# Two-layer transformer tower with product-key experts and gated mixture of experts

A Trainium2 kernel in raw Bass, and a series of changes to it. Each change is traced through the code, then its result is given.

Event and value rows are gathered, combined with an embedded number and carried as h for four sequences of 512 tokens through two attention blocks, a product-key expert layer and a gated mixture of experts. Each attention runs 32 units per sequence, eight heads by four token tiles: PE writes logits, DVE takes the row maximum, ACT the exponential, Pool the normalisation, PE the transposes and the product with v. The transposed exponentials are stored as a high part copied by ACT and a low part subtracted by DVE, both read from the same PSUM bank. Every engine runs its own instruction stream, and counted semaphores such as a.ex, a.nr, a.tr, a.hi, a.lo and a.pv order the streams and guard the rotating buffers and the eight PSUM banks.

## The inputs

The reference program's inputs, by name, type and shape:

~~~text
x: int32 [4, 512]
itok_BS_0_4999: int32 [4, 512]
fside_BS_numeric_value: float32 [4, 512]
mask_BS_i1_0: int32 [4, 512]
L0_tok_event_table: float32 [5000, 128]
L0_tok_value_table: float32 [1250, 128]
L0_tok_w1: float32 [1, 64]
L0_tok_b1: float32 [64]
L0_tok_w2: float32 [64, 128]
L0_tok_b2: float32 [128]
L0_attn_Wq: float32 [128, 128]
L0_attn_bq: float32 [128]
L0_attn_Wk: float32 [128, 128]
L0_attn_bk: float32 [128]
L0_attn_Wv: float32 [128, 128]
L0_attn_bv: float32 [128]
L0_attn_Wo: float32 [128, 128]
L0_attn_bo: float32 [128]
L0_ffn_Wq: float32 [128, 1024]
L0_ffn_bq: float32 [1024]
L0_ffn_keys: float32 [8, 2, 64, 64]
L0_ffn_w_down: float32 [4096, 128]
L0_ffn_w_up: float32 [4096, 128]
L1_attn_w_q: float32 [128, 512]
L1_attn_w_k: float32 [128, 512]
L1_attn_w_v: float32 [128, 512]
L1_attn_w_out: float32 [512, 128]
L1_attn_b_out: float32 [128]
L1_ffn_gate_weight: float32 [128, 16]
L1_ffn_w1: float32 [16, 128, 128]
L1_ffn_b1: float32 [16, 128]
L1_ffn_w2: float32 [16, 128, 128]
L1_ffn_b2: float32 [16, 128]
~~~

## The kernel

This version passes the check below. Parts that the changes do not touch are left out, as marked.

~~~python
import concourse.bass as bass
from concourse import mybir
from contextlib import ExitStack
def tower(nc, x_idx, val_idx, num_rows, mask_idx, event_table, value_table, tok_w1, tok_b1, tok_w2b2,
          a0_wqkv, a0_bqkv, a0_wo, a0_bo, pk_wqT, pk_bq, pk_keys, pk_down, pk_up,
          a1_wq, a1_wk, a1_wv, a1_wo, a1_bo, moe_gate, moe_w1, moe_b1, moe_w2, moe_b2, out):
    F32, F16, F32R = mybir.dt.float32, mybir.dt.float16, mybir.dt.float32r
    I32, U32, U16 = mybir.dt.int32, mybir.dt.uint32, mybir.dt.uint16
    ALU, ACT, AX = mybir.AluOpType, mybir.ActivationFunctionType, mybir.AxisListType
    ds = bass.ds
    P = 128
    B, S, D = 4, 512, 128
    TPB = S // P
    NT = B * TPB
    EPS = 1e-5
    HD = tok_w1.shape[0]
    H = 8
    UNITS = H * TPB
    DH0 = D // H
    AUG = 32
    HPG = P // AUG
    DH1 = 64
    NK, TOP = 64, 8
    HK = H * TOP
    NU, NV = 128, 32
    HALF = P // 2
    GT = 16
    GP = HALF // GT
    T2 = HALF // 2
    P_UNIT = 1024.0
    NG = NV // 4
    IG = 4
    NE, CAP = 16, S // 16 * 2
    EP = 32
    EMB = (0, 4, 5, 6)
    VD, VP = GP - 1, GP + 1
    LOGITS = (0, 1, 6)
    KEY_BANKS = (1, 2, 3, 0)
    FIRST_QKV = (4, 5, 6, 7)
    DRAIN_QKV = (7, 6, 0, 1)
    EARLY_GATHERS = 13
    KT_EARLY = 4
    GATED = 10
    with ExitStack() as ctx:
        def sb(name, shape, dt=F32):
            return ctx.enter_context(nc.sbuf_tensor(name, shape, dt))
        def sem(name):
            return ctx.enter_context(nc.semaphore(name))
        bank = [ctx.enter_context(nc.psum_tensor(f"bank{i}", [P, 512], F32))[:, :] for i in range(2)]
        quad = ctx.enter_context(nc.psum_tensor("quad", [P, 4, 512], F32))
        bank += [quad[:, i, :] for i in range(4)]
        bank += [ctx.enter_context(nc.psum_tensor(f"bank{i}", [P, 512], F32))[:, :] for i in (6, 7)]
# ... lines 53 to 58 left out
        def h_tile(t):
            return h[:, ds(t * D, D)]
# ... lines 61 to 83 left out
        class Scope:
            def __init__(self):
                self.stack = ExitStack()
            def sb(self, name, shape, dt=F32):
                return self.stack.enter_context(nc.sbuf_tensor(name, shape, dt))
            def close(self):
                self.stack.close()
# ... lines 91 to 158 left out
        def half(q):
            return slice(q * UNITS // 2, (q + 1) * UNITS // 2)
        def weigh_args(t, c, k, weights):
            tok = slice(c * GT + k * GT // 2, c * GT + (k + 1) * GT // 2)
            return (vals.rearrange("p v (q t) -> p v q t", q=2)[:, :, :, tok],
                    relu_in_t[:, t % 2].rearrange("p v (q t) -> p v q t", q=2)[:, :, :, tok],
                    weights.rearrange("p (t q v) -> p v q t", q=2, v=NV), ALU.mult)
        def xnT_tile(t):
            return xnT[:, (t % TPB) * P:(t % TPB + 1) * P]
        sD = Scope()
        mD = AttentionMemory("a1", sD, 2)
        oT1 = sD.sb("oT1", [P, H, S])
        wo1 = sD.sb("wo1", [P, H, D])
        wq1 = wd_t[:, 0:512]
        QP = H // 2
        NP1 = QP + H + TPB
        wk1 = wd_t[:, 1024:2048]
        wv1 = wd_t[:, 2048:2560]
        sD.close()
        sE = Scope()
        w1_flat = wu_t[:, 0:NE * P]
        w2_flat = wu_t[:, NE * P:NE * (P + D)]
# ... lines 181 to 203 left out
            def __init__(self, n):
                self.var = sem(n + "_var_ready")
                self.rstd = sem(n + "_rstd_ready")
                self.xn = sem(n + "_xn_ready")
                self.ps = sem(n + "_xnT_in_psum")
                self.sb = sem(n + "_xnT_in_sbuf")
        lnB, lnC, lnD, lnE = LN("lnB"), LN("lnC"), LN("lnD"), LN("lnE")
        class ATT:
            def __init__(self, n, mem, oT, group, scale):
                self.mem, self.oT, self.group, self.scale = mem, oT, group, scale
                self.groups = H // group
# ... lines 215 to 240 left out
        z_sum, z_rec, ext_step, one_v_rdy = sem("z_summed"), sem("z_reciprocal"), sem("one_of_eight_steps"), sem("one_v_ready")
        uvpT_ps, uvpT_sb, onehot = sem("uvpT_in_psum"), sem("uvpT_in_sbuf"), sem("onehot_ready")
        g_ps, g_cp, vals_rdy, vals_pool = sem("g_in_psum"), sem("g_copied"), sem("vals_ready"), sem("vals_by_pool")
        in_ps, relu_rdy = sem("inner_in_psum"), sem("relu_ready")
        ffn_ps, ffn_add = sem("ffn_in_psum"), sem("ffn_added")
        lg_ps, lg_exp_in, lg_exp, aff_rdy = sem("gate_in_psum"), sem("gate_exp_in"), sem("gate_exp"), sem("aff_ready")
        affT_ps, affT_sb, gT_rdy, gN_ps, gN_rdy = sem("affT_in_psum"), sem("affT_in_sbuf"), sem("gT_ready"), sem("gN_in_psum"), sem("gN_ready")
        hid_ps, hid_sb, y_ps, y_add, b2_ps = sem("hid_in_psum"), sem("hid_ready"), sem("y_in_psum"), sem("y_added"), sem("b2_in_psum")
        seq_done = sem("sequence_done")
        y0_sb, ld_wo1 = sem("y0_in_sbuf"), sem("ld_wo1")
        block = ctx.enter_context(nc.Block())
        @block.sync
        def _(sp):
            sp.dma_start(idx_e[:], x_idx).then_inc(ld_idx, 16)
            sp.dma_start(idx_v[:], val_idx).then_inc(ld_idx, 16)
            sp.dma_start(mask_i[:], mask_idx).then_inc(ld_tok, 16)
            sp.dma_start(num_b, num_rows.partition_broadcast(HD)).then_inc(ld_tok, 16)
            sp.dma_start(w1c[:], tok_w1).then_inc(ld_tok, 16)
            sp.dma_start(b1c[:], tok_b1).then_inc(ld_tok, 16)
            sp.dma_start(w2b2[:], tok_w2b2).then_inc(ld_tok, 16)
            sp.dma_start(bo0[:], a0_bo).then_inc(ld_a0, 16)
            sp.dma_start(bo1[:], a1_bo).then_inc(ld_a1, 16)
            sp.dma_start(gate_w[:], moe_gate).then_inc(ld_moe, 16)
            sp.dma_start(b1e[:], moe_b1).then_inc(ld_moe, 16)
            sp.dma_start(bq_s[:], pk_bq).then_inc(ld_pk, 16)
            sp.dma_start(b2e[:], moe_b2).then_inc(ld_moe, 16)
            sp.dma_start(wqkv0[:], a0_wqkv).then_inc(ld_a0, 16)
            sp.dma_start(bqkv0[:], a0_bqkv.partition_broadcast(P)).then_inc(ld_a0, 16)
            sp.dma_start(wo0[:], a0_wo.rearrange("p (g d) -> p g d", g=H // HPG)).then_inc(ld_a0, 16)
            sp.dma_start(wqT_s, pk_wqT.rearrange("p (h d) -> p h d", h=H)).then_inc(ld_pk, 16)
            sp.dma_start(keys_s, pk_keys.rearrange("p (h d) -> p h d", h=H)).then_inc(ld_pk, 16)
            sp.wait_ge(h_ready, B)
            sp.dma_start(wd_t[:], pk_down).then_inc(ld_exp, 16)
            sp.dma_start(wu_t[:], pk_up).then_inc(ld_exp, 16)
            sp.wait_ge(relu_rdy, NT * NV // IG)
            sp.dma_start(wq1, a1_wq).then_inc(ld_a1, 16)
            sp.dma_start(wk1, a1_wk).then_inc(ld_a1, 16)
            sp.dma_start(wv1, a1_wv).then_inc(ld_a1, 16)
            sp.wait_ge(ffn_add, NT)
            sp.dma_start(wo1[:], a1_wo.rearrange("p (h d) -> p h d", h=H)).then_inc(ld_wo1, 16)
            sp.dma_start(w1_flat, moe_w1).then_inc(ld_moe, 16)
            sp.dma_start(w2_flat, moe_w2).then_inc(ld_moe, 16)
            for n, b in enumerate((1, 2, 3, 0)):
                sp.wait_ge(seq_done, n + 1)
                sp.dma_start(out[b].rearrange("(j p) d -> p j d", p=P),
                             h[:, b * S:(b + 1) * S].rearrange("p (j d) -> p j d", j=TPB)).then_inc(out_dma, 16)
            sp.wait_ge(out_dma, 16 * B)
        @block.gpsimd
        def _(pool):
# ... lines 290 to 296 left out
            def gather(first, stop):
                for n in range(first, stop):
                    t, (rows, idx, table) = n // 2, ((ev_rows, idx_e, event_table), (vv_rows, idx_v, value_table))[n % 2]
                    nc.gpsimd.indirect_dma_start(
                        out=rows[:, t * D:(t + 1) * D], out_offset=None, in_=table,
                        in_offset=bass.IndirectOffsetOnAxis(ap=idx[:, t:t + 1].bitcast(U32), axis=0)).then_inc(gath[t // TPB], 16)
            pool.wait_ge(ld_idx, 32)
            gather(0, EARLY_GATHERS)
            def rstd_step(ln, i, n):
                pool.wait_ge(ln.var, i + 1)
                nc.gpsimd.tensor_tensor(rstd[:, 0:n], veps[:, 0:n], mhalf[:, 0:n], ALU.pow).then_inc(ln.rstd, 1)
            def normalise(a, b, early_ln=None):
                m = a.mem
                for s in range(UNITS):
                    if early_ln is not None and s == UNITS - 7:
                        rstd_step(early_ln, b + 1, TPB)
                    pool.wait_ge(a.rc, b * UNITS + s + 1)
                    if s >= 3:
                        pool.wait_ge(a.tr, b * UNITS + s - 2)
                    nc.gpsimd.tensor_tensor(m.en[:, s % 3, :], m.e[:, s % 3, :],
                                            m.rrec[:, s % 4:s % 4 + 1].to_broadcast([P, S]),
                                            ALU.mult).then_inc(a.nr, 1)
            rstd_step(lnB, 0, TPB)
            gather(EARLY_GATHERS, 2 * NT)
            with pool.Fori(0, B - 1) as b:
                normalise(a0, b, lnB)
            normalise(a0, B - 1)
            rstd_step(lnC, 0, TPB)
            nc.gpsimd.iota(iota_u[:], [[1, NU], [0, 2]], base=0, channel_multiplier=0,
                           allow_small_or_imprecise_dtypes=True)
            nc.gpsimd.iota(iota8[:], [[1, TOP], [0, HK]], base=0, channel_multiplier=0,
                           allow_small_or_imprecise_dtypes=True)
# ... lines 329 to 331 left out
            nc.gpsimd.tensor_scalar(iota_v[:], iota_u[:, 0:NV], 0.5, None, ALU.add)
            nc.gpsimd.memset(psp[:], 0.0).then_inc(consts, 1)
            def weigh_second(t):
                for n, (c, k, slot) in enumerate(((0, 0, 2), (0, 1, 0), (1, 1, 1), (2, 1, 0), (3, 1, 1))):
                    pool.wait_ge(g_cp, t * VP + n + 1)
                    if n == 0:
                        pool.wait_ge(relu_rdy, (t + 1) * NG)
                        pool.wait_ge(onehot, (t + 1) * GP)
                    nc.gpsimd.tensor_tensor(*weigh_args(t, c, k, g_sb[:, slot, :])).then_inc(vals_pool, 1)
            def split_p(t):
                both = [P, 2, HK]
                pool.wait_ge(z_rdy, t + 1)
                nc.gpsimd.tensor_tensor(p32[:].rearrange("p (h k) -> p h k", h=H), pe_[:],
                                        pz[:, 2].unsqueeze(2).to_broadcast([P, H, TOP]), ALU.mult).then_inc(p_done, 1)
                pool.drain()
                if t:
                    pool.wait_ge(uvpT_ps, t)
                nc.gpsimd.tensor_copy(uvp[:, 2], p32[:].unsqueeze(1).to_broadcast(both))
                pool.drain()
                nc.gpsimd.tensor_tensor(uvp[:, 3], p32[:].unsqueeze(1).to_broadcast(both), uvp[:, 2],
                                        ALU.subtract).then_inc(p_split, 1)
            def normalise_xn(i):
                if i:
                    pool.wait_ge(lnC.ps, i * TPB)
                pool.drain()
                for j in range(TPB):
                    last = nc.gpsimd.tensor_scalar(xn[:, j, :], h_tile(i * TPB + j), mv[:, j, 0:1], rstd[:, j:j + 1],
                                                   ALU.subtract, ALU.mult)
                last.then_inc(lnC.xn, 1)
# ... lines 361 to 364 left out
                if t % TPB == 0 and t // TPB + 1 < B:
                    rstd_step(lnC, t // TPB + 1, TPB)
                    normalise_xn(t // TPB + 1)
                if t + 2 < NT:
                    split_p(t + 2)
            rstd_step(lnD, 0, TPB)
            with pool.Fori(0, B - 1) as b:
                normalise(a1, b)
                rstd_step(lnD, b + 1, TPB)
            normalise(a1, B - 1)
            with pool.Fori(0, B) as b:
                rstd_step(lnE, b, TPB)
        @block.scalar
        def _(act):
            def copy_xnT(ln, i, n=S, src=None, dst=None):
                act.wait_ge(ln.ps, i + 1)
                nc.scalar.copy(xnT[:, 0:n] if dst is None else dst,
                               bank[7][:, 0:n]).then_inc(ln.sb, 1)
            def attention(a, b, next_ln=None, n=None, dst=None, tail=None, early_ln=None):
                m = a.mem
                def exp(s):
                    act.wait_ge(a.mx, b * UNITS + s + 1)
                    if s >= 3:
                        act.wait_ge(a.nr, b * UNITS + s - 2)
                    nc.scalar.activation(m.e[:, s % 3, :], bank[LOGITS[s % 3]][:, :], ACT.Exp,
                                         bias=m.negmax[:, s % 4:s % 4 + 1],
                                         accum_out=m.rowsum[:, s % 4:s % 4 + 1]).then_inc(a.ex, 1)
                def expT_hi(s):
                    hd, j = s // TPB, s % TPB
                    act.wait_ge(a.tr, b * UNITS + s + 1)
                    if j == 0 and hd >= 2:
                        act.wait_ge(a.pv, b * UNITS + TPB * (hd - 1))
                    nc.scalar.copy(m.eT[:, hd % 2, 0, :, j * P:(j + 1) * P],
                                   bank[2 + s % 2].rearrange("p (c n) -> p c n", c=TPB)).then_inc(a.hi, 1)
                def outT(g):
                    act.wait_ge(a.pv, b * UNITS + TPB * a.group * (g + 1))
                    nc.scalar.copy(a.oT[:, g, :], bank[4 + g % 2]).then_inc(a.ots, 1)
                for s in range(UNITS + 9):
                    if s < UNITS:
                        exp(s)
                    if 0 <= s - 3 < UNITS:
                        expT_hi(s - 3)
                    done = s - 8
                    if done > 0 and done % (TPB * a.group) == 0:
                        outT(done // (TPB * a.group) - 1)
                    if s == UNITS + 4 and next_ln is not None:
                        copy_xnT(next_ln, b + 1 if n is None else n, dst=dst)
                    if s == UNITS - 2 and early_ln is not None:
                        copy_xnT(early_ln, b + 1)
                    if tail is not None:
                        tail(s)
            act.wait_ge(ld_tok, 80)
            for b in range(B):
                nc.scalar.activation(tanhT[0:HD, b * S:(b + 1) * S], num_b[:, b * S:(b + 1) * S], ACT.Tanh,
                                     bias=b1c[:, 0:1], scale=w1c[:, 0:1]).then_inc(tanh_done, 1)
            def copy_kT(b, n):
                act.wait_ge(augT_ps, b * 2 * H + n + 1)
                nc.scalar.copy(mB.kT[:, 0, n, :], bank[n % 4][:, :]).then_inc(augT_act, 1)
            def heads0(b):
                act.wait_ge(qkv_sb, b * TPB + TPB)
# ... lines 425 to 431 left out
                act.wait_ge(k_aug_rdy, b + 1)
                nc.scalar.copy(k_st[:, half(0), :, 0, :].bitcast(F32R), k_aug[:, half(0)].unsqueeze(2).to_broadcast(both)).then_inc(st_hi, 1)
                act.wait_ge(sig2, b + 1)
                nc.scalar.activation(st0[:, 2], st0[:, 1], ACT.Sqrt).then_inc(sigma, 1)
                nc.scalar.copy(k_st[:, half(1), :, 0, :].bitcast(F32R), k_aug[:, half(1)].unsqueeze(2).to_broadcast(both)).then_inc(st_hi, 1)
                nc.scalar.activation(table_out[:, 1:2], ones[0:1, 0:1], ACT.Exp)
                act.wait_ge(nf, b + 1)
# ... lines 439 to 442 left out
                for q in range(2):
                    nc.scalar.copy(q_st[:, half(q), 0:2, :].bitcast(F32R), q_aug[:, half(q)].unsqueeze(2).to_broadcast(both)).then_inc(st_hi, 1)
                for n in range(KT_EARLY, H):
                    copy_kT(b, n)
# ... lines 447 to 451 left out
                for n in range(0, H, 2):
                    act.wait_ge(augT_ps, b * 2 * H + H + n + 1)
                    nc.scalar.copy(mB.qT[:, n, :], bank[n % 4][:, :]).then_inc(augT_act, 1)
            act.wait_ge(consts, 1)
            copy_xnT(lnB, 0)
            for n in range(2):
                act.wait_ge(kw_ps, n + 1)
                nc.scalar.copy(keyw[:, n * 512:(n + 1) * 512], bank[KEY_BANKS[n]][:, :]).then_inc(kw_sb, 1)
            act.wait_ge(kb_zero, 1)
            for n in range(2):
                act.wait_ge(kw_ps, n + 3)
                nc.scalar.copy(keyb[0:1, n * 512:(n + 1) * 512], bank[KEY_BANKS[2 + n]][0:1, :]).then_inc(kw_sb, 1)
            heads0(0)
            with act.Fori(0, B - 1) as b:
                attention(a0, b, early_ln=lnB)
                heads0(b + 1)
            def copy_xnT_tile(t):
                copy_xnT(lnC, t, P, dst=xnT_tile(t))
            def copy_scores(t):
                if t >= 2:
                    act.wait_ge(idx_rdy, t - 1)
                for q in range(2):
                    act.wait_ge(sc_ps, t * 2 + q + 1)
                    nc.scalar.copy(sc[:, t % 2, 4 * q:4 * q + 4].rearrange("p h a n -> p (h a n)"),
                                   bank[q][:, :]).then_inc(sc_sb, 1)
# ... lines 477 to 496 left out
            def softmax_exp(t):
                act.wait_ge(best, t + 1)
                nc.scalar.activation(pe_[:], pe_[:], ACT.Exp).then_inc(pexp, 1)
# ... lines 500 to 510 left out
            def copy_weights(t, first, last):
                for c in range(first, last):
                    act.wait_ge(g_ps, t * GP + c + 1)
                    if c == 0:
                        nc.scalar.copy(g_sb[:, 2, :], quad[:, 0, :]).then_inc(g_cp, 1)
                    if c >= 2:
                        act.wait_ge(vals_pool, t * VP + c)
                    nc.scalar.copy(g_sb[:, c % 2, :], quad[:, 2 * (c % 2) + 1, :]).then_inc(g_cp, 1)
            def first_scores(s):
                if s == UNITS + 4:
                    copy_xnT_tile(0)
                if s == UNITS + 6:
                    copy_scores(0)
# ... lines 524 to 553 left out
            def heads1(b):
                for n in range(NP1):
                    act.wait_ge(p1_ps, b * NP1 + n + 1)
                    src = bank[n % 4][:, :]
                    if n < QP:
                        nc.scalar.mul(mD.qT[0:DH1, 2 * n, :], src[0:DH1, :], a1.scale)
                        nc.scalar.mul(mD.qT[DH1:P, 2 * n + 1, :], src[DH1:P, :], a1.scale).then_inc(p1_hi, 1)
                    elif n < QP + H:
                        nc.scalar.copy(mD.kT[:, 0, n - QP, :], src).then_inc(p1_hi, 1)
                    else:
                        nc.scalar.copy(mD.v[:, n - QP - H, :, 0:DH1],
# ... lines 565 to 575 left out
            def gelu(b, e):
                act.wait_ge(hid_ps, b * NE + e + 1)
                if isinstance(b, int) and b == 0 and e < 2:
                    pass
                else:
                    act.wait_ge(y_ps, b * NE + e - 1)
                nc.scalar.activation(hidT[:, e % 2, :], bank[e % 2][:, :], ACT.Gelu_apprx_tanh,
                                     bias=b1e[:, e:e + 1]).then_inc(hid_sb, 1)
            def keep_y0(e):
                act.wait_ge(y_ps, e + 1)
                nc.scalar.copy(y0[:, e, :], bank[2 + e % 2]).then_inc(y0_sb, 1)
            gelu(0, 0)
            act.wait_ge(affT_ps, 1)
            nc.scalar.copy(affT, bank[7][:, :]).then_inc(affT_sb, 1)
            for e in range(1, NE):
                gelu(0, e)
                keep_y0(e - 1)
                if e == GATED + 1:
                    act.wait_ge(gN_ps, 1)
                    nc.scalar.copy(gN, bank[6][:, :]).then_inc(gN_rdy, 1)
            keep_y0(NE - 1)
            with act.Fori(1, B) as b:
# ... lines 598 to 600 left out
        def _(dve):
            V = nc.vector
            def ln_stats(ln, first, n):
# ... lines 604 to 608 left out
                dve.drain()
                V.tensor_scalar(veps[:, 0:n], mv[:, 0:n, 1], EPS, None, ALU.add).then_inc(ln.var, 1)
            def ln_scale(ln, i, first, n):
                if ln is lnE and i:
# ... lines 613 to 618 left out
            def layer_norm(ln, i, first, n):
                ln_stats(ln, first, n)
                ln_scale(ln, i, first, n)
            def attention(a, b, next_ln=None, n=None, early_ln=None, drained=None):
                m = a.mem
                n = b + 1 if n is None else n
                def rowmax(s):
                    dve.wait_ge(a.qk, b * UNITS + s + 1)
                    V.tensor_reduce(m.negmax[:, s % 4:s % 4 + 1], bank[LOGITS[s % 3]][:, :], AX.X, ALU.max,
                                    negate=True).then_inc(a.mx, 1)
                def invert(s):
                    dve.wait_ge(a.ex, b * UNITS + s + 1)
                    if s >= 4:
                        dve.wait_ge(a.nr, b * UNITS + s - 3)
                    V.reciprocal(m.rrec[:, s % 4:s % 4 + 1], m.rowsum[:, s % 4:s % 4 + 1]).then_inc(a.rc, 1)
                def expT_lo(s):
                    hd, j = s // TPB, s % TPB
                    dve.wait_ge(a.hi, b * UNITS + s + 1)
                    part = m.eT[:, hd % 2, :, :, j * P:(j + 1) * P]
                    V.tensor_tensor(part[:, 1], bank[2 + s % 2].rearrange("p (c n) -> p c n", c=TPB),
                                    part[:, 0].bitcast(F32), ALU.subtract).then_inc(a.lo, 1)
                for s in range(UNITS + 4):
                    if s < UNITS:
                        rowmax(s)
                    if 0 <= s - 1 < UNITS:
                        invert(s - 1)
                    if drained is not None:
                        drained(s)
                    if 0 <= s - 4 < UNITS:
# ... lines 648 to 656 left out
            def residual(a, b):
                dve.wait_ge(a.proj, b + 1)
                V.tensor_tensor(h[:, ds(b * S, S)], h[:, ds(b * S, S)], bank[6], ALU.add).then_inc(a.add, 1)
            V.memset(tanhT[HD:HD + 1, :], 1.0).then_inc(tanh_done, 1)
            V.memset(keyb[:].bitcast(F32), 0.0).then_inc(kb_zero, 1)
# ... lines 662 to 669 left out
            def embed_numbers(b):
                dve.wait_ge(emb_ps, b + 1)
                V.tensor_tensor(h[:, b * S:(b + 1) * S].rearrange("p (j d) -> p j d", j=TPB),
                                bank[EMB[b]][:, :].rearrange("p (j d) -> p j d", j=TPB),
                                mask_f[:, b * TPB:(b + 1) * TPB].unsqueeze(2).to_broadcast([P, TPB, D]),
                                ALU.mult).then_inc(emb_masked, 1)
            def embed(b):
                span = slice(b * S, (b + 1) * S)
                dve.wait_ge(gath[b], 16 * 2 * TPB)
                V.tensor_tensor(ev_rows[:, span], ev_rows[:, span], vv_rows[:, span], ALU.add)
                dve.drain()
                V.tensor_tensor(h[:, span], h[:, span], ev_rows[:, span], ALU.add).then_inc(h_ready, 1)
                dve.drain()
            def add_bias(b, j, banks):
                dve.wait_ge(qkv_ps, b * TPB + j + 1)
                V.tensor_tensor(qkv0[:, j, :], bank[banks[j]][:, 0:3 * D], bqkv0[:], ALU.add).then_inc(qkv_sb, 1)
            def heads0(b, before=None):
                def wide(s):
                    return st0[:, s].unsqueeze(3).to_broadcast([P, TPB, H, DH0])
# ... lines 689 to 696 left out
                dve.wait_ge(squares, 3 * b + 1)
                V.tensor_reduce(ka[:, :, :, DH0], k2, AX.X, ALU.add).then_inc(k_aug_rdy, 1)
                dve.drain()
                V.tensor_tensor(dev, q4, wide(0), ALU.subtract).then_inc(dev_rdy, 1)
# ... lines 701 to 704 left out
                dve.drain()
                V.tensor_scalar(st0[:, 1], st0[:, 1], 1.0 / DH0, EPS, ALU.mult, ALU.add).then_inc(sig2, 1)
                dve.wait_ge(squares, 3 * b + 3)
                V.tensor_reduce(st0[:, 8], q2, AX.X, ALU.add)
                def k_low(q):
                    dve.wait_ge(st_hi, 4 * b + q + 1)
                    V.tensor_tensor(k_st[:, half(q), :, 1, :].bitcast(F32R), k_aug[:, half(q)].unsqueeze(2).to_broadcast(both),
                                    k_st[:, half(q), :, 0, :], ALU.subtract).then_inc(st_lo, 1)
# ... lines 713 to 748 left out
            def keyb_low():
                for n in range(2):
                    dve.wait_ge(kw_sb, n + 3)
                    cols = slice(n * 512, (n + 1) * 512)
                    V.tensor_tensor(keyb[32:33, cols], bank[KEY_BANKS[2 + n]][0:1, :], keyb[0:1, cols].bitcast(F32),
                                    ALU.subtract).then_inc(kb_lo, 1)
# ... lines 755 to 764 left out
            def biases(b):
                def at(s):
                    if s in (UNITS, UNITS + 1):
                        for j in range(2 * (s - UNITS), 2 * (s - UNITS) + 2):
                            add_bias(b, j, DRAIN_QKV)
                return at
# ... lines 771 to 774 left out
            def half_max(t):
                dve.wait_ge(sc_sb, 2 * t + 2)
                for n in range(2 * H):
                    last = V.max(m8[:, n // 2, n % 2, :], sc[:, t % 2, n // 2, n % 2, :])
                last.then_inc(m8_rdy, 1)
# ... lines 780 to 788 left out
            def pair_scores():
                V.tensor_tensor(pair_s[:], m8[:, :, 0, :].unsqueeze(3).to_broadcast([P, H, TOP, TOP]),
                                m8[:, :, 1, :].unsqueeze(2).to_broadcast([P, H, TOP, TOP]), ALU.add).then_inc(pair_rdy, 1)
            def pair_max(t):
                dve.wait_ge(pair_rdy, t + 1)
                for n in range(H):
                    last = V.max(b8[:, n, :], pair_s[:, n].rearrange("p a b -> p (a b)"))
                last.then_inc(b8_rdy, 1)
# ... lines 797 to 805 left out
            def positions(t):
                flat = bi[:].rearrange("p h k -> p (h k)")
                dve.wait_ge(bi_rdy, t + 1)
                V.tensor_scalar(bab[:, 1], flat, TOP - 1, None, ALU.bitwise_and)
                V.tensor_scalar(bab[:, 0], flat, 3, None, ALU.logical_shift_right).then_inc(bab_rdy, 1)
                dve.wait_ge(pexp, t + 1)
                V.tensor_reduce(pz[:, 0], pe_[:], AX.X, ALU.add).then_inc(z_sum, 1)
            def expert_numbers(t):
                both = [P, 2, HK]
# ... lines 815 to 836 left out
                for s in (1, 0):
                    dve.wait_ge(ext_step, steps + 7 + s)
                    V.tensor_tensor(ij[:, s], ext[:, s, 0], ext[:, s, 1], ALU.add).then_inc(ij_rdy, 1)
                if t:
                    dve.wait_ge(uvpT_ps, t)
# ... lines 842 to 845 left out
                V.scalar_tensor_tensor(uvp[:, 0], ij[:, 1:2].to_broadcast(both), 0.0, ij[:, 0:1].to_broadcast(both),
                                       ALU.is_ge, ALU.add).then_inc(uv_rdy, 1)
            def token_pairs(row, n, values):
                return row.rearrange("p (t a) -> p t a", a=2).unsqueeze(2).to_broadcast([P, n, values, 2])
            def one_v_half(t, q):
                n = T2 // 2
                span = slice(q * n, (q + 1) * n)
                dve.wait_ge(uvpT_sb, t + 1)
                V.tensor_tensor(one_v[:, span], iota_v[:].unsqueeze(1).to_broadcast([P, n, NV, 2]),
                                token_pairs(uv[:, t % 2, 1, q * HALF // 2:(q + 1) * HALF // 2], n, NV),
                                ALU.is_equal).then_inc(one_v_rdy, 1)
# ... lines 857 to 867 left out
            def weigh(t, c):
                dve.wait_ge(g_ps, t * GP + c + 1)
                if c == 1:
                    dve.wait_ge(relu_rdy, (t + 1) * NG)
                V.tensor_tensor(*weigh_args(t, c, 0, quad[:, 2 * (c % 2), :])).then_inc(vals_rdy, 1)
            def ffn_residual(t):
                dve.wait_ge(ffn_ps, t + 1)
                V.tensor_tensor(h_tile(t), h_tile(t), bank[6][:, 0:D], ALU.add).then_inc(ffn_add, 1)
            dve.wait_ge(consts, 2)
            for t in range(2):
# ... lines 878 to 918 left out
            def heads1(b, before=None):
                for n in range(NP1):
# ... lines 921 to 933 left out
                    else:
                        part = mD.v[:, n - QP - H, :, :]
                        V.tensor_tensor(part[:, :, DH1:P], src.rearrange("p (h d) -> p h d", h=H),
                                        part[:, :, 0:DH1].bitcast(F32), ALU.subtract).then_inc(p1_lo, 1)
            layer_norm(lnD, 0, 0, TPB)
            heads1(0)
# ... lines 940 to 975 left out
            for b in range(B):
                dve.wait_ge(b2_ps, b + 1)
                V.tensor_tensor(h[:, b * S:(b + 1) * S], h[:, b * S:(b + 1) * S], bank[4 + b % 2],
                                ALU.add).then_inc(y_add, 1)
            dve.drain()
            def add_y0(e):
                for j in range(TPB):
                    last = V.scalar_tensor_tensor(h[:, j * D:(j + 1) * D], y0[:, e, j * D:(j + 1) * D],
                                                  gN[:, j * P + e:j * P + e + 1], h[:, j * D:(j + 1) * D],
                                                  ALU.mult, ALU.add)
                return last
# ... lines 987 to 1009 left out
        def _(pe):
            mm, tp = nc.tensor.matmul, nc.tensor.transpose
            def transpose_xn(ln, i, n=TPB):
                pe.wait_ge(ln.xn, i + 1)
                for j in range(n):
                    last = tp(bank[7][:, j * P:(j + 1) * P], xn[:, j, :], ident[:])
                last.then_inc(ln.ps, 1)
            def attention(a, b, logits, next_ln=None, n=None, tail=None, early_ln=None, drained=None):
                m = a.mem
                def expT(s):
                    pe.wait_ge(a.nr, b * UNITS + s + 1)
                    if s >= 2:
                        pe.wait_ge(a.lo, b * UNITS + s - 1)
                    for c in range(TPB):
                        last = tp(bank[2 + s % 2][:, c * P:(c + 1) * P], m.en[:, s % 3, c * P:(c + 1) * P], ident[:])
                    last.then_inc(a.tr, 1)
                def pv(s):
                    hd, c = s // TPB, s % TPB
                    g = hd // a.group
                    if c == 0:
                        pe.wait_ge(a.lo, b * UNITS + TPB * (hd + 1))
                    if s % (TPB * a.group) == 0 and g >= 2:
                        pe.wait_ge(a.ots, b * a.groups + g - 1)
                    for part in range(2):
                        last = mm(bank[4 + g % 2], m.v[:, c, hd, :], m.eT[:, hd % 2, part, c, :],
                                  start=(hd % a.group == 0 and c == 0 and part == 0),
                                  stop=(hd % a.group == a.group - 1 and c == TPB - 1 and part == 1))
                    last.then_inc(a.pv, 1)
                for s in range(UNITS + 8):
                    if s < UNITS:
                        if s >= 3:
                            pe.wait_ge(a.ex, b * UNITS + s - 2)
                        logits(s)
                    if drained is not None:
                        drained(s)
                    if 0 <= s - 3 < UNITS:
                        expT(s - 3)
                    if s >= 8:
                        pv(s - 8)
                    if s == UNITS - 4 and early_ln is not None:
                        transpose_xn(early_ln, b + 1)
                    if s == UNITS + 3 and next_ln is not None:
                        transpose_xn(next_ln, b + 1 if n is None else n)
                    if tail is not None:
                        tail(s)
            def project(a, b, wo, bo, beside=None):
                pe.wait_ge(a.ots, b * a.groups + a.groups)
                for j in range(TPB):
                    dst = bank[6][:, j * D:(j + 1) * D]
                    for g in range(a.groups):
                        mm(dst, a.oT[:, g, j * P:(j + 1) * P], wo(g), start=(g == 0), stop=False)
                    last = mm(dst, ones[0:1, :], bo, start=False, stop=True)
                    if j == TPB - 1:
                        last.then_inc(a.proj, 1)
                    elif beside is not None:
                        beside(j)
            pe.wait_ge(ld_tok, 80)
            pe.wait_ge(tanh_done, B + 1)
            for b in range(B):
# ... lines 1069 to 1085 left out
            def logits0(s):
                hd, j = s // TPB, s % TPB
                mm(bank[LOGITS[s % 3]][:, :], mB.qT[:, hd, j * P:(j + 1) * P], mB.kT[:, 0, hd, :],
                   start=True, stop=True).then_inc(a0.qk, 1)
            def project0(b):
                project(a0, b, lambda g: wo0[:, g, :], bo0[:])
            def qkv_product(j, banks):
                mm(bank[banks[j]][:, 0:3 * D], xnT[:, j * P:(j + 1) * P], wqkv0[:], start=True, stop=True).then_inc(qkv_ps, 1)
            def qkv_products(b):
                def at(s):
# ... lines 1096 to 1098 left out
                    if s == UNITS:
                        pe.wait_ge(a0.ex, b * UNITS + UNITS - 2)
                        qkv_product(1, DRAIN_QKV)
                    if s == UNITS + 1:
                        for j in (2, 3):
                            pe.wait_ge(a0.ex, b * UNITS + UNITS + j - 3)
                            qkv_product(j, DRAIN_QKV)
                return at
            def heads0(b, before=None):
# ... lines 1108 to 1116 left out
                for n in range(2 * H):
# ... lines 1118 to 1122 left out
                    if n >= 4:
                        if n - 4 < H or n % 2 == 0:
                            pe.wait_ge(augT_act, b * 12 + (n - 3 if n - 4 < H else H + (n - 4 - H) // 2 + 1))
                        else:
                            pe.wait_ge(augT_dve, b * 4 + (n - 4 - H) // 2 + 1)
# ... lines 1128 to 1141 left out
            def transpose_tile(t):
                pe.wait_ge(lnC.xn, t // TPB + 1)
                if t >= 2:
                    pe.wait_ge(uvpT_sb, max(min(t - 1, 2), t - 2))
                tp(bank[7][:, 0:P], xn[:, t % TPB, :], ident[:]).then_inc(lnC.ps, 1)
            def score_products(t, inner_done):
                pe.wait_ge(lnC.sb, t + 1)
                if inner_done:
                    pe.wait_ge(relu_rdy, inner_done * NG)
                elif t:
                    pe.wait_ge(sc_sb, 2 * t)
                for q in range(2):
                    span = slice(q * 512, (q + 1) * 512)
                    mm(bank[q][:, :], xnT_tile(t), keyw[:, span], start=True, stop=False)
                    mm(bank[q][:, :], ones_r[:], keyb[:, span], start=False, stop=True).then_inc(sc_ps, 1)
            def scores(t, inner_done):
                transpose_tile(t)
                score_products(t, inner_done)
            def first_scores(s):
                if s == UNITS + 3:
                    transpose_tile(0)
                if s == UNITS + 5:
                    pe.wait_ge(a0.ex, B * UNITS)
                    score_products(0, 0)
            attention(a0, B - 1, logits0, tail=first_scores)
            project0(B - 1)
            pe.wait_ge(consts, 2)
            pe.wait_ge(ld_exp, 32)
            def transpose_uvp(t):
                pe.wait_ge(uv_rdy, t + 1)
# ... lines 1172 to 1230 left out
            def logits1(s):
                hd, j = s // TPB, s % TPB
                for part in range(2):
                    last = mm(bank[LOGITS[s % 3]][:, :], mD.qT[:, hd, j * P:(j + 1) * P], mD.kT[:, part, hd, :],
                              start=(part == 0), stop=(part == 1))
                last.then_inc(a1.qk, 1)
            def project1(b, beside=None):
                pe.wait_ge(ld_wo1, 16)
                project(a1, b, lambda g: wo1[:, g, :], bo1[:], beside)
            def heads1(b, before=None):
# ... lines 1241 to 1259 left out
            def transpose_early(j):
                if j in (0, 2):
                    b = 1 + j // 2
                    pe.wait_ge(lnE.sb, b)
                    transpose_xn(lnE, b)
            attention(a1, B - 1, logits1, lnE, 0)
            project1(B - 1, transpose_early)
            def gate(b):
                pe.wait_ge(lnE.sb, b + 1)
                for j in range(TPB):
                    last = mm(bank[6][:, (j * B + b) * NE:(j * B + b + 1) * NE],
                              xnT_all[:, b * S + j * P:b * S + (j + 1) * P], gate_w[:], start=True, stop=True)
                last.then_inc(lg_ps, 1)
            pe.wait_ge(ld_moe, 80)
            pe.wait_ge(a1.add, B)
            gate(0)
            gate(1)
            pe.wait_ge(lnE.sb, B - 1)
            transpose_xn(lnE, B - 1)
            gate(2)
            gate(3)
            def up(b, e):
                if not (isinstance(b, int) and b == 0 and e < 2):
                    pe.wait_ge(hid_sb, b * NE + e - 1)
                mm(bank[e % 2][:, :], w1e[:, e, :], xnT_all[:, ds(b * S, S)], start=True, stop=True).then_inc(hid_ps, 1)
            def down(b, e):
                pe.wait_ge(hid_sb, b * NE + e + 1)
                for j in range(TPB):
                    last = mm(bank[2 + e % 2][:, j * D:(j + 1) * D], hidT[:, e % 2, j * P:(j + 1) * P], w2e[:, e, :],
                              start=True, stop=True)
                last.then_inc(y_ps, 1)
            def b2_term(b):
                if b >= 2:
                    pe.wait_ge(y_add, b - 1)
                for j in range(TPB):
                    last = mm(bank[4 + b % 2][:, j * D:(j + 1) * D], gT[b * EP:(b + 1) * EP, j * P:(j + 1) * P],
                              b2e[b * EP:(b + 1) * EP, :], start=True, stop=True)
                last.then_inc(b2_ps, 1)
# ... lines 1298 to 1323 left out
_OUT = ((4, 512, 128), "float32")
def kernel(**inputs):
# ... lines 1326 to 1329 left out
    P, H, NK = 128, 8, 64
    c = np.ascontiguousarray
    def twice(w):
        return c(np.broadcast_to(w.reshape(P, 8, 1, 64), (P, 8, 2, 64))).reshape(P, 1024)
    def by_distance(w):
        w = w.reshape(64, 2, 32, P)
        return c(np.stack([w[:, 0, ::-1], w[:, 1]], 1)).reshape(P, 32, P)
# ... lines 1337 to 1342 left out
    arrays = {
# ... lines 1344 to 1356 left out
        "a0_bo": g["L0_attn_bo"][None],
        "pk_wqT": c(g["L0_ffn_Wq"].reshape(P, H, P).transpose(2, 1, 0).reshape(P, H * P)),
        "pk_bq": c(g["L0_ffn_bq"].reshape(H, P).T),
        "pk_keys": kbd.reshape(P, H * P),
        "pk_down": c(by_distance(g["L0_ffn_w_down"]).transpose(2, 1, 0)).reshape(P, 4096),
        "pk_up": by_distance(g["L0_ffn_w_up"]).reshape(P, 4096),
        "a1_wq": g["L1_attn_w_q"],
        "a1_wk": twice(g["L1_attn_w_k"]),
        "a1_wv": g["L1_attn_w_v"],
        "a1_wo": c(np.broadcast_to(g["L1_attn_w_out"].reshape(8, 1, 64, P), (8, 2, 64, P))
                   .transpose(1, 2, 0, 3)).reshape(P, 8 * P),
        "a1_bo": g["L1_attn_b_out"][None],
        "moe_gate": g["L1_ffn_gate_weight"],
        "moe_w1": c(g["L1_ffn_w1"].transpose(1, 0, 2).reshape(P, 2048)),
        "moe_b1": c(g["L1_ffn_b1"].T),
        "moe_w2": c(g["L1_ffn_w2"].transpose(1, 0, 2).reshape(P, 2048)),
        "moe_b2": b2.reshape(P, 128),
    }
    nc = bacc.Bacc("TRN2", target_bir_lowering=False, num_devices=1)
    aps = {k: nc.dram_tensor("in_" + k, a.shape, mybir.dt.from_np(a.dtype), kind="ExternalInput").ap()
           for k, a in arrays.items()}
    out = nc.dram_tensor("out_0", _OUT[0], mybir.dt.float32, kind="ExternalOutput").ap()
# ... lines 1379 to 1382 left out
~~~

## The check

Each version is built for the chip and then run in the instruction-level simulator with its race detector on. The run must end, and the outputs must be finite and agree with the reference within bounds. A version can fail by a data race (a PSUM bank conflict among them), a semaphore race, a deadlock, NaN or inf, wrong values, a read of memory that it has not written, or a refusal by the build. The simulator fills memory that was never written with NaN and refuses most reads of bytes that still belong to an earlier tile.

## Change 1, to the kernel above

~~~diff
--- before.py
+++ after.py
@@ -400,6 +400,8 @@
                     act.wait_ge(a.pv, b * UNITS + TPB * a.group * (g + 1))
                     nc.scalar.copy(a.oT[:, g, :], bank[4 + g % 2]).then_inc(a.ots, 1)
                 for s in range(UNITS + 9):
+                    if s == UNITS - 3 and early_ln is not None:
+                        copy_xnT(early_ln, b + 1)
                     if s < UNITS:
                         exp(s)
                     if 0 <= s - 3 < UNITS:
@@ -1047,8 +1049,10 @@
                     if s >= 8:
                         pv(s - 8)
                     if s == UNITS - 4 and early_ln is not None:
+                        pe.wait_ge(a.lo, b * UNITS + UNITS - 8)
                         transpose_xn(early_ln, b + 1)
                     if s == UNITS + 3 and next_ln is not None:
+                        pe.wait_ge(a.lo, b * UNITS + UNITS - 2)
                         transpose_xn(next_ln, b + 1 if n is None else n)
                     if tail is not None:
                         tail(s)
~~~

The change adds a copy_xnT(early_ln, b + 1) call to ACT's attention loop at s == UNITS - 3, and puts a wait on a.lo before each of PE's transpose_xn calls in attention. Two things are to be checked: whether every read of bank[7] by copy_xnT is finished before qkv_product writes that bank, and whether both new a.lo counts are reached without needing PE to advance.

Before the loop `copy_xnT(lnB, 0)` raises lnB.sb to 1. In trip 0 the new call raises it to 2 once lnB.ps is 2; the old call at `s == UNITS - 2` finds lnB.ps already met, reads bank[7] again and raises lnB.sb to 3. With one copy per trip the count reached 2 here, so PE's unchanged lines ask for 2 at most, and the first copy grants it. DRAIN_QKV[0] is 7, and add_bias counts qkv_ps by j, so product 0 comes before product 1. Product 1's `pe.wait_ge(a0.ex, b * UNITS + UNITS - 2)` needs only exp(29), and expT(28)'s a.lo count of 27 needs expT_hi(26); ACT issues both before the second copy at s = 30. PE can therefore write bank[7] during that read. Later trips also find lnB.sb ahead of the copy, but trip 0 comes first.

The a.lo count UNITS - 8 = 24 equals expT(25)'s wait, passed earlier in step 28. UNITS - 2 = 30 equals expT(31)'s at step 34. Neither stalls PE; the unordered second read of bank[7] remains.

Verdict: it fails with a data race.

Result: the version failed with a data race.

~~~text
PsumBankConflict: PSUM bank conflict (core 0): Activation READ(bank7) and the earlier PE WRITE(bank7) both use PSUM bank 7, partitions 0-31, and nothing orders them: the earlier instruction is PE instruction #299 and engine Activation is only synchronized with PE instructions through #295. Two engines may not access one 2048-byte PSUM bank within the same 32-partition quadrant at the same time, reads included and whether or not their bytes overlap (here partitions 0-127 on PE and 0-127 on Activation): the bank is one single-ported RAM per partition and the hardware does not arbitrate. On trn2 the NEFF runs to completion and NRT reports TRAINIUM_NC_ERROR_TYPE_PSUM_COLLISION (NRT_EXEC_COMPLETED_WITH_ERR, code 1004), a colliding read can return corrupted data and a colliding Activation or DVE write is mostly dropped; measured for every pairing of a PE write, an Activation read or write and a DVE read or write in one block, clean across quadrants and across banks. Order the two with a semaphore wait, or put them on different banks. (neuron-cc's scheduler fences such pairs, in a pass concourse does not run; Tile serializes the accesses to each PSUM bank.)
[cut]
~~~

## Change 2, to the kernel above

~~~diff
--- before.py
+++ after.py
@@ -167,8 +167,9 @@
             return xnT[:, (t % TPB) * P:(t % TPB + 1) * P]
         sD = Scope()
         mD = AttentionMemory("a1", sD, 2)
-        oT1 = sD.sb("oT1", [P, H, S])
-        wo1 = sD.sb("wo1", [P, H, D])
+        oT1 = sD.sb("oT1", [P, H // 2, S])
+        wo1 = sD.sb("wo1", [P, H // 2, D])
+        o_parts = sD.sb("o_parts", [P, 2, 2, S])
         wq1 = wd_t[:, 0:512]
         QP = H // 2
         NP1 = QP + H + TPB
@@ -247,6 +248,7 @@
         affT_ps, affT_sb, gT_rdy, gN_ps, gN_rdy = sem("affT_in_psum"), sem("affT_in_sbuf"), sem("gT_ready"), sem("gN_in_psum"), sem("gN_ready")
         hid_ps, hid_sb, y_ps, y_add, b2_ps = sem("hid_in_psum"), sem("hid_ready"), sem("y_in_psum"), sem("y_added"), sem("b2_in_psum")
         seq_done = sem("sequence_done")
+        o_added = sem("a1_parts_added")
         y0_sb, ld_wo1 = sem("y0_in_sbuf"), sem("ld_wo1")
         block = ctx.enter_context(nc.Block())
         @block.sync
@@ -305,11 +307,20 @@
             def rstd_step(ln, i, n):
                 pool.wait_ge(ln.var, i + 1)
                 nc.gpsimd.tensor_tensor(rstd[:, 0:n], veps[:, 0:n], mhalf[:, 0:n], ALU.pow).then_inc(ln.rstd, 1)
+            def add_parts(b, pair):
+                pool.wait_ge(a1.ots, b * H + 2 * pair + 2)
+                nc.gpsimd.tensor_tensor(oT1[:, pair, :], o_parts[:, pair % 2, 0, :], o_parts[:, pair % 2, 1, :],
+                                        ALU.add).then_inc(o_added, 1)
+            def last_parts(b):
+                for pair in range((UNITS - 1 - 10) // (2 * TPB), H // 2):
+                    add_parts(b, pair)
             def normalise(a, b, early_ln=None):
                 m = a.mem
                 for s in range(UNITS):
                     if early_ln is not None and s == UNITS - 7:
                         rstd_step(early_ln, b + 1, TPB)
+                    if a is a1 and s >= 10 + 2 * TPB and (s - 10) % (2 * TPB) == 0:
+                        add_parts(b, (s - 10) // (2 * TPB) - 1)
                     pool.wait_ge(a.rc, b * UNITS + s + 1)
                     if s >= 3:
                         pool.wait_ge(a.tr, b * UNITS + s - 2)
@@ -371,8 +382,11 @@
             with pool.Fori(0, B - 1) as b:
                 normalise(a1, b)
                 rstd_step(lnD, b + 1, TPB)
+                last_parts(b)
             normalise(a1, B - 1)
-            with pool.Fori(0, B) as b:
+            rstd_step(lnE, 0, TPB)
+            last_parts(B - 1)
+            for b in range(1, B):
                 rstd_step(lnE, b, TPB)
         @block.scalar
         def _(act):
@@ -398,7 +412,14 @@
                                    bank[2 + s % 2].rearrange("p (c n) -> p c n", c=TPB)).then_inc(a.hi, 1)
                 def outT(g):
                     act.wait_ge(a.pv, b * UNITS + TPB * a.group * (g + 1))
-                    nc.scalar.copy(a.oT[:, g, :], bank[4 + g % 2]).then_inc(a.ots, 1)
+                    if a is a0:
+                        nc.scalar.copy(a.oT[:, g, :], bank[4 + g % 2]).then_inc(a.ots, 1)
+                    else:
+                        if g >= 4 and g % 2 == 0:
+                            act.wait_ge(o_added, b * (H // 2) + g // 2 - 1)
+                        rows = slice(g % 2 * DH1, (g % 2 + 1) * DH1)
+                        nc.scalar.copy(o_parts[rows, g // 2 % 2, 0, :], bank[4 + g % 2][0:DH1, :])
+                        nc.scalar.copy(o_parts[rows, g // 2 % 2, 1, :], bank[4 + g % 2][DH1:P, :]).then_inc(a.ots, 1)
                 for s in range(UNITS + 9):
                     if s < UNITS:
                         exp(s)
@@ -1053,10 +1074,13 @@
                     if tail is not None:
                         tail(s)
             def project(a, b, wo, bo, beside=None):
-                pe.wait_ge(a.ots, b * a.groups + a.groups)
+                if a is a0:
+                    pe.wait_ge(a.ots, b * a.groups + a.groups)
+                else:
+                    pe.wait_ge(o_added, b * (H // 2) + H // 2)
                 for j in range(TPB):
                     dst = bank[6][:, j * D:(j + 1) * D]
-                    for g in range(a.groups):
+                    for g in range(a.groups if a is a0 else H // 2):
                         mm(dst, a.oT[:, g, j * P:(j + 1) * P], wo(g), start=(g == 0), stop=False)
                     last = mm(dst, ones[0:1, :], bo, start=False, stop=True)
                     if j == TPB - 1:
@@ -1363,8 +1387,7 @@
         "a1_wq": g["L1_attn_w_q"],
         "a1_wk": twice(g["L1_attn_w_k"]),
         "a1_wv": g["L1_attn_w_v"],
-        "a1_wo": c(np.broadcast_to(g["L1_attn_w_out"].reshape(8, 1, 64, P), (8, 2, 64, P))
-                   .transpose(1, 2, 0, 3)).reshape(P, 8 * P),
+        "a1_wo": c(g["L1_attn_w_out"].reshape(4, P, P).transpose(1, 0, 2)).reshape(P, 4 * P),
         "a1_bo": g["L1_attn_b_out"][None],
         "moe_gate": g["L1_ffn_gate_weight"],
         "moe_w1": c(g["L1_ffn_w1"].transpose(1, 0, 2).reshape(P, 2048)),
~~~

The change gathers the output halves of head pairs in o_parts, has Pool add each pair into a smaller oT1, and packs a1_wo without duplication, with last_parts placed after rstd_step. Two things are to be checked: whether the DMA into wo1 has source and destination views that agree, and whether the o_added and a1.ots counts protect each o_parts slot without a circular wait.

The array a1_wo is now [128, 512]. The source view with h=H is 128 by 8 by 64; wo1 is [128, 4, 128]. Both walk 512 consecutive elements of each of 128 rows in the same order, so row p arrives unchanged. Column g * 128 + d holds output weight row g * 128 + p, and wo1[:, g, :] matches oT1's pair g: head 2g on rows 0-63, head 2g + 1 on rows 64-127.

add_parts waits for a1.ots `b * H + 2 * pair + 2`, both heads copied. Pairs 0 and 1 are added at steps 18 and 26. outT(4) and outT(6) wait for o_added 1 and 2 of the sequence, the adds that free slots 0 and 1. The next sequence's first outT depends, through a.pv, a.lo, a.hi and a.tr, on a.nr from Pool instructions behind last_parts; each core runs its shares in order, on the same partitions. Between sequences oT1 was guarded by outT's a.pv wait, and add_parts, behind a1.ots, follows that wait.

ACT raises a1.ots 2 and 4 in its steps 16 and 24, after expT_hi(13) and expT_hi(21); these need expT(13) and expT(21), so a.nr 14 and 22, behind Pool's 18 and 26. Pair 3 needs pv(31) at PE step 39; the rstd_step wanted at step 35 is issued before last_parts. No circle forms.

Verdict: it passes the check.

Result: the version passed the check.

## Change 3, to the kernel above

~~~diff
--- before.py
+++ after.py
@@ -167,8 +167,9 @@
             return xnT[:, (t % TPB) * P:(t % TPB + 1) * P]
         sD = Scope()
         mD = AttentionMemory("a1", sD, 2)
-        oT1 = sD.sb("oT1", [P, H, S])
-        wo1 = sD.sb("wo1", [P, H, D])
+        oT1 = sD.sb("oT1", [P, H // 2, S])
+        wo1 = sD.sb("wo1", [P, H // 2, D])
+        o_parts = sD.sb("o_parts", [DH1, 2, 2, S])
         wq1 = wd_t[:, 0:512]
         QP = H // 2
         NP1 = QP + H + TPB
@@ -247,6 +248,7 @@
         affT_ps, affT_sb, gT_rdy, gN_ps, gN_rdy = sem("affT_in_psum"), sem("affT_in_sbuf"), sem("gT_ready"), sem("gN_in_psum"), sem("gN_ready")
         hid_ps, hid_sb, y_ps, y_add, b2_ps = sem("hid_in_psum"), sem("hid_ready"), sem("y_in_psum"), sem("y_added"), sem("b2_in_psum")
         seq_done = sem("sequence_done")
+        o_added = sem("a1_parts_added")
         y0_sb, ld_wo1 = sem("y0_in_sbuf"), sem("ld_wo1")
         block = ctx.enter_context(nc.Block())
         @block.sync
@@ -277,7 +279,7 @@
             sp.dma_start(wk1, a1_wk).then_inc(ld_a1, 16)
             sp.dma_start(wv1, a1_wv).then_inc(ld_a1, 16)
             sp.wait_ge(ffn_add, NT)
-            sp.dma_start(wo1[:], a1_wo.rearrange("p (h d) -> p h d", h=H)).then_inc(ld_wo1, 16)
+            sp.dma_start(wo1[:], a1_wo.rearrange("p (h d) -> p h d", h=H // 2)).then_inc(ld_wo1, 16)
             sp.dma_start(w1_flat, moe_w1).then_inc(ld_moe, 16)
             sp.dma_start(w2_flat, moe_w2).then_inc(ld_moe, 16)
             for n, b in enumerate((1, 2, 3, 0)):
@@ -305,17 +307,28 @@
             def rstd_step(ln, i, n):
                 pool.wait_ge(ln.var, i + 1)
                 nc.gpsimd.tensor_tensor(rstd[:, 0:n], veps[:, 0:n], mhalf[:, 0:n], ALU.pow).then_inc(ln.rstd, 1)
+            def add_parts(b, hd):
+                pool.wait_ge(a1.ots, b * H + hd + 1)
+                rows = slice(hd % 2 * DH1, (hd % 2 + 1) * DH1)
+                nc.gpsimd.tensor_tensor(oT1[rows, hd // 2, :], o_parts[:, hd % 2, 0, :], o_parts[:, hd % 2, 1, :],
+                                        ALU.add).then_inc(o_added, 1)
             def normalise(a, b, early_ln=None):
                 m = a.mem
                 for s in range(UNITS):
                     if early_ln is not None and s == UNITS - 7:
                         rstd_step(early_ln, b + 1, TPB)
+                    hd = (s - 10) // TPB - 1
+                    if a is a1 and s >= 10 + TPB and (s - 10) % TPB == 0:
+                        add_parts(b, hd)
                     pool.wait_ge(a.rc, b * UNITS + s + 1)
                     if s >= 3:
                         pool.wait_ge(a.tr, b * UNITS + s - 2)
                     nc.gpsimd.tensor_tensor(m.en[:, s % 3, :], m.e[:, s % 3, :],
                                             m.rrec[:, s % 4:s % 4 + 1].to_broadcast([P, S]),
                                             ALU.mult).then_inc(a.nr, 1)
+                if a is a1:
+                    for hd in range((UNITS - 1 - 10) // TPB, H):
+                        add_parts(b, hd)
             rstd_step(lnB, 0, TPB)
             gather(EARLY_GATHERS, 2 * NT)
             with pool.Fori(0, B - 1) as b:
@@ -398,7 +411,13 @@
                                    bank[2 + s % 2].rearrange("p (c n) -> p c n", c=TPB)).then_inc(a.hi, 1)
                 def outT(g):
                     act.wait_ge(a.pv, b * UNITS + TPB * a.group * (g + 1))
-                    nc.scalar.copy(a.oT[:, g, :], bank[4 + g % 2]).then_inc(a.ots, 1)
+                    if a is a0:
+                        nc.scalar.copy(a.oT[:, g, :], bank[4 + g % 2]).then_inc(a.ots, 1)
+                    else:
+                        if g >= 2:
+                            act.wait_ge(o_added, b * H + g - 1)
+                        nc.scalar.copy(o_parts[:, g % 2, 0, :], bank[4 + g % 2][0:DH1, :])
+                        nc.scalar.copy(o_parts[:, g % 2, 1, :], bank[4 + g % 2][DH1:P, :]).then_inc(a.ots, 1)
                 for s in range(UNITS + 9):
                     if s < UNITS:
                         exp(s)
@@ -1053,10 +1072,13 @@
                     if tail is not None:
                         tail(s)
             def project(a, b, wo, bo, beside=None):
-                pe.wait_ge(a.ots, b * a.groups + a.groups)
+                if a is a0:
+                    pe.wait_ge(a.ots, b * a.groups + a.groups)
+                else:
+                    pe.wait_ge(o_added, b * H + H)
                 for j in range(TPB):
                     dst = bank[6][:, j * D:(j + 1) * D]
-                    for g in range(a.groups):
+                    for g in range(a.groups if a is a0 else H // 2):
                         mm(dst, a.oT[:, g, j * P:(j + 1) * P], wo(g), start=(g == 0), stop=False)
                     last = mm(dst, ones[0:1, :], bo, start=False, stop=True)
                     if j == TPB - 1:
@@ -1363,8 +1385,7 @@
         "a1_wq": g["L1_attn_w_q"],
         "a1_wk": twice(g["L1_attn_w_k"]),
         "a1_wv": g["L1_attn_w_v"],
-        "a1_wo": c(np.broadcast_to(g["L1_attn_w_out"].reshape(8, 1, 64, P), (8, 2, 64, P))
-                   .transpose(1, 2, 0, 3)).reshape(P, 8 * P),
+        "a1_wo": c(g["L1_attn_w_out"].reshape(4, P, P).transpose(1, 0, 2)).reshape(P, 4 * P),
         "a1_bo": g["L1_attn_b_out"][None],
         "moe_gate": g["L1_ffn_gate_weight"],
         "moe_w1": c(g["L1_ffn_w1"].transpose(1, 0, 2).reshape(P, 2048)),
~~~

The change stores each head's two output halves in a 64-partition o_parts, has Pool add them into the head's rows of a half-sized oT1, and packs a1_wo without duplication. Two things are to be checked: whether add_parts may write oT1 rows on partitions other than its inputs', and whether normalise's closing add_parts calls can complete before the following rstd_step is needed.

For odd hd, add_parts reads o_parts on partitions 0-63 and writes oT1 rows 64-127. Its 64 rows go to cores 0 to 3, so core 0 reads 0-15 and writes 64-79. The instruction before add_parts(b, 1), at step 18, normalises unit 17 over 128 partitions, and there core 4 writes 64-79 of m.en. The Trainium skill's "GPSIMD Engine Reference" says that a core starts the next instruction when its own share is finished, without waiting for the other cores. Pool's newest knowledge of its own work is unit 17's wait for a.tr 15, which needs expT(14) and so a.nr 15: units 15 to 17 are uncovered. The wait for a1.ots 2 follows pv(7), which is older. Core 0 can write partitions 64-79 while core 4 still writes them.

Heads 5 to 7 close normalise, and head 7 needs a1.ots 8 of the sequence, from pv(31) at PE step 39. In the last sequence PE waits at step 35 for lnE.xn, whose rows need the rstd_step queued behind those adds. That circle is a second fault, but step 18 of the first sequence comes before it.

Verdict: it fails with a data race.

Result: the version failed with a data race.

~~~text
RaceCondition: Serialization hazard (Pool instruction with Q7 core 4 writing SBUF partitions 64-79 then Pool instruction with Q7 core 0 writing SBUF partitions 64-79): the earlier instruction is Pool instruction #344 and engine Pool is only synchronized with Pool instructions through #341 when the current instruction issues; two Q7 cores both reading, or both writing, the same 16 SBUF partitions at the same time can corrupt data and hang the Pool engine (seen on trn2 hardware). Make the Pool engine wait for the earlier instruction's completion before it issues the current one.
Earlier instruction:
[cut]
~~~
